# A change to a kernel

A Trainium2 kernel in raw Bass. Each change is traced through the code before it is run; then its result is given, and at the end why.

## The inputs

The reference program's inputs, by name, type and shape:

~~~text
L0_attn_x: float32 [4, 1024, 128]
L0_attn_w_q: float32 [128, 1024]
L0_attn_w_k: float32 [128, 1024]
L0_attn_w_v: float32 [128, 1024]
L0_attn_w_proj: float32 [1024, 128]
L0_attn_b_proj: float32 [128]
L0_attn_ln_gamma: float32 [128]
L0_attn_ln_beta: float32 [128]
L0_ffn_gate_w: float32 [32, 128]
L0_ffn_gate_bias: float32 [32]
L0_ffn_w_gate: float32 [32, 64, 128]
L0_ffn_w_up: float32 [32, 64, 128]
L0_ffn_w_down: float32 [32, 128, 64]
L0_ffn_sh_gate: float32 [128, 128]
L0_ffn_sh_up: float32 [128, 128]
L0_ffn_sh_down: float32 [128, 128]
L1_attn_W_qkv: float32 [128, 384]
L1_attn_b_qkv: float32 [384]
L1_attn_W_out: float32 [128, 128]
L1_attn_b_out: float32 [128]
L1_ffn_Wg: float32 [128, 8]
L1_ffn_bg: float32 [8]
L1_ffn_W1: float32 [8, 128, 512]
L1_ffn_b1: float32 [8, 512]
L1_ffn_W2: float32 [8, 512, 128]
L1_ffn_b2: float32 [8, 128]
L1_ffn_gamma: float32 [128]
L1_ffn_beta: float32 [128]
L2_attn_A_real: float32 [128]
L2_attn_A_imag: float32 [128]
L2_attn_B_real: float32 [128]
L2_attn_B_imag: float32 [128]
L2_attn_C_real: float32 [128]
L2_attn_C_imag: float32 [128]
L2_attn_D: float32 [128]
L2_ffn_w_router: float32 [128, 8]
L2_ffn_b_router: float32 [8]
L2_ffn_w1: float32 [8, 128, 512]
L2_ffn_b1: float32 [8, 512]
L2_ffn_w2: float32 [8, 512, 128]
L2_ffn_b2: float32 [8, 128]
L3_attn_Wq: float32 [128, 256]
L3_attn_bq: float32 [256]
L3_attn_Wk: float32 [128, 256]
L3_attn_bk: float32 [256]
L3_attn_Wv: float32 [128, 256]
L3_attn_bv: float32 [256]
L3_attn_Wg: float32 [128, 256]
L3_attn_bg: float32 [256]
L3_attn_Wo: float32 [256, 128]
L3_attn_bo: float32 [128]
L3_ffn_index_b: int32 [256]
L3_ffn_index_t: int32 [256]
L3_ffn_sw1: float32 [64, 128]
L3_ffn_sb1: float32 [64]
L3_ffn_sw2: float32 [64, 128]
L3_ffn_sb2: float32 [64]
L3_ffn_sw3: float32 [128, 64]
L3_ffn_sb3: float32 [128]
L3_ffn_s_ln_g: float32 [64]
L3_ffn_s_ln_b: float32 [64]
L3_ffn_sg_w: float32 [1, 128]
L3_ffn_sg_b: float32 [1]
L3_ffn_eg_w: float32 [8, 128]
L3_ffn_eg_b: float32 [8]
L3_ffn_exp_bias: float32 [8]
L3_ffn_ew1: float32 [8, 64, 128]
L3_ffn_eb1: float32 [8, 64]
L3_ffn_ew2: float32 [8, 64, 128]
L3_ffn_eb2: float32 [8, 64]
L3_ffn_ew3: float32 [8, 128, 64]
L3_ffn_eb3: float32 [8, 128]
L3_ffn_sel_ln_g: float32 [64]
L3_ffn_sel_ln_b: float32 [64]
~~~

## The kernel

This version passes the check below. Parts that the changes do not touch are left out, as marked.

~~~python
import concourse.bass as bass
from concourse import mybir
from contextlib import ExitStack
F32 = mybir.dt.float32
F16 = mybir.dt.float16
BF16 = mybir.dt.bfloat16
I32 = mybir.dt.int32
U32 = mybir.dt.uint32
ALU = mybir.AluOpType
ACT = mybir.ActivationFunctionType
AX = mybir.AxisListType
P = 128
D = 128
BATCH, SEQ = 4, 1024
TOK = BATCH * SEQ
NT = TOK // P
CH = 512
NCH = TOK // CH
TPC = CH // P
DMA = 16
# ... lines 21 to 24 left out
    def __init__(self, nc, name):
        self.nc, self.name, self.stack, self.sems = nc, name, ExitStack(), []
# ... lines 27 to 33 left out
    def sb(self, name, shape, dt=F32):
        return self.stack.enter_context(self.nc.sbuf_tensor(f"{self.name}_{name}", shape, dt))
    def ps(self, name, shape, dt=F32):
        return self.stack.enter_context(self.nc.psum_tensor(f"{self.name}_{name}", shape, dt))
    def sem(self, name):
        self.sems.append(self.nc.alloc_semaphore(f"{self.name}_{name}"))
        return self.sems[-1]
# ... lines 41 to 43 left out
    def __init__(self, eng, sem):
        self.eng, self.sem, self.n = eng, sem, 0
    def __call__(self, ins, base=0):
# ... lines 47 to 55 left out
        cleared, made = st.sem("cleared"), st.sem("made")
        block = st.block()
        @block.gpsimd
        def _(pool):
            nc.gpsimd.memset(ident[:], 0.0).then_inc(cleared, 1)
            pool.wait_ge(cleared, 1)
            nc.gpsimd.affine_select(out=ident[:], in_=ident[:], compare_op=ALU.not_equal, fill=1.0, base=0,
                                    pattern=[[-1, P]], channel_multiplier=1).then_inc(made, 1)
            pool.wait_ge(made, 1)
class FirstNorm:
    NG = 4
    GT = NT // NG
    def __init__(self, st, nc, ident, x_d, x, xn, xnT, turns):
        self.nc, self.ident, self.x_d, self.x, self.xn, self.xnT, self.turns = nc, ident, x_d, x, xn, xnT, turns
        self.stats, self.moments = st.sb("stats", [P, NT, 6]), st.sb("moments", [P, NT, 2])
        self.var, self.std, self.rstd, self.shift = (st.sb(n, [P, NT]) for n in ("norm_var", "norm_std", "norm_rstd", "norm_shift"))
        self.loaded = [st.sem(f"x_in{g}") for g in range(self.NG)]
        self.step, self.var_ready, self.std_ready, self.xn_ready, self.scale_ready, self.turned, self.evacuated = (
            st.sem(n) for n in ("norm_step", "var_ready", "std_ready", "xn_ready", "scale_ready", "x_turned", "x_evacuated"))
# ... lines 75 to 78 left out
    def load(self, sp):
        for g in range(self.NG):
            sp.dma_start(self.x[:, self.own(g), :], rows(self.x_d)[:, self.own(g), :]).then_inc(self.loaded[g], DMA)
    def begin(self, dve):
        self.dve, self.link = dve, Chain(dve, self.step)
    def statistics(self, g):
        V, c = self.nc.vector, self.own(g)
# ... lines 86 to 94 left out
        V, c = self.nc.vector, self.own(g)
        self.dve.wait_ge(self.std_ready, g + 1)
        self.link(V.reciprocal(self.rstd[:, c], self.std[:, c]))
        V.scalar_tensor_tensor(out=self.shift[:, c].unsqueeze(2), in0=self.moments[:, c, 0:1], scalar=-1.0, in1=self.rstd[:, c].unsqueeze(2),
                               op0=ALU.mult, op1=ALU.mult).then_inc(self.scale_ready, 1)
    def normalise_first(self):
        V = self.nc.vector
# ... lines 102 to 115 left out
    def turn(self, pe, g):
        pe.wait_ge(self.xn_ready, g + 1)
        if g >= 2:
            pe.wait_ge(self.evacuated, g - 1)
        for n, t in enumerate(self.tiles(g)):
            last = self.nc.tensor.transpose(self.turns[g % 2][:, n * P:(n + 1) * P], self.xn[:, t, :], self.ident[:])
        last.then_inc(self.turned, 1)
# ... lines 123 to 161 left out
        half_max, ones = st.sb("half_max", [P, heads, KT, 2]), st.sb("ones", [P, 32])
# ... lines 163 to 171 left out
        small = st.ps("small", [P, CH])
# ... lines 173 to 182 left out
        block = st.block()
# ... lines 184 to 191 left out
        def inputs():
            tokens = [(xnT[:, b * SEQ:(b + 1) * SEQ], [x[:, b * SEQ:(b + 1) * SEQ] for x in x_all], X_SCALE) for b in range(BATCH)]
            return tokens[:1] + [(w_in[:, n, :], [part[:, n, :] for part in w_all], W_SCALE) for n in range(3)] + tokens[1:]
# ... lines 195 to 522 left out
            def turn(i, c, any_before):
                dve.wait_ge(merged, NC * i + c + 1)
                if any_before:
                    dve.wait_ge(shift_out, DMA * BLOCKS * (NC * (i - 1) + c + 1))
                V.transpose(nmaxT[:, c, :], nmax[:, c, :]).then_inc(max_ready, 1)
# ... lines 528 to 592 left out
class NarrowInputs:
    HEADS, R, HG, PAIR = 16, 8, 4, 2
    NP, COL, NG, ROWS = HG // PAIR, P // HG, HEADS // HG, P // PAIR
    Q_PARTS, K_PARTS = (0, 0, 1, 1, 0, 2), (0, 1, 0, 1, 2, 0)
    KT = SEQ // P
    LOADS = 2 * len(Q_PARTS) * PAIR
    FIRST_STORES = 2 * 3 + NG
    STORES = FIRST_STORES
    def __init__(self, ctx, nc, q_d, k_d, v_d):
        self.nc, self.q_d, self.k_d, self.v_d = nc, q_d, k_d, v_d
        sb = lambda name, shape, dt: ctx.enter_context(nc.sbuf_tensor(f"narrow_{name}", shape, dt))
        self.qe, self.ke = (sb(n, [P, 2, self.NP, SEQ], BF16) for n in ("qe", "ke"))
        self.v = sb("v", [P, 2, self.KT, self.HG, self.COL], F32)
        self.late, self.late_v = [sb(f"late{n}", [P, 2, SEQ], BF16) for n in range(3)], sb("late_v", [P, self.KT, D], F32)
        sem = lambda name: nc.alloc_semaphore(f"narrow_{name}")
        self.loaded, self.v_loaded = ([sem(f"{n}{s}") for s in range(2)] for n in ("loaded", "v_loaded"))
        self.filled, self.first_stored, self.stored = sem("filled"), sem("first_stored"), sem("inputs_stored")
# ... lines 610 to 616 left out
    def load(self, sp, i, slot):
        b, g, count = i // self.NG, i % self.NG, self.HG * self.R
        for dst, src, order in ((self.qe, self.q_d, self.Q_PARTS), (self.ke, self.k_d, self.K_PARTS)):
            for blk, part in enumerate(order):
                parts = src[part][bass.ds(g * count, count), bass.ds(b * SEQ, SEQ)].rearrange("(m n r) t -> n r m t", n=self.PAIR, r=self.R)
                for n in range(self.PAIR):
                    row = n * self.ROWS + blk * self.R
                    sp.dma_start(dst[row:row + self.R, slot, :, :], parts[n]).then_inc(self.loaded[slot], DMA)
    def store_late(self, sp):
        cols, width = slice(TOK - SEQ, TOK), self.HG * self.R
        for j, dst in enumerate((self.q_d, self.k_d)):
# ... lines 628 to 638 left out
def narrow_attention_stage(nc, inputs, o_d, l_d, max_d, owner_d, attention, beside):
    R, HG, PAIR, NP, COL, NG, KT = (inputs.R, inputs.HG, inputs.PAIR, inputs.NP, inputs.COL, inputs.NG, inputs.KT)
    STACK = len(inputs.Q_PARTS) * R
    ROWS = inputs.ROWS
# ... lines 643 to 658 left out
    with Stage(nc, "attn1") as st:
        qe, ke, v, loaded, v_loaded, LOADS = inputs.qe, inputs.ke, inputs.v, inputs.loaded, inputs.v_loaded, inputs.LOADS
# ... lines 661 to 672 left out
        peeked, maxed, merged, max_ready, scored, exped, weighed, read_out = (
            st.sem(n) for n in ("peeked", "maxed", "merged", "max_ready", "scored", "exped", "weighed", "read_out"))
        block = st.block()
        SHIFTS = PAIR
        STORES = 2 * HG
        BLOCKS = P // BLK
# ... lines 679 to 739 left out
        def _(pool):
            for c in range(NQ):
                nc.gpsimd.memset(nmax[:, c, :], 0.0).then_inc(cleared, 1)
            for half in range(NQ):
                nc.gpsimd.memset(out[:, half, 0:1], 0.0).then_inc(stored[half], 1)
            def hold(n):
                pool.wait_ge(scored, U * (n // SENDS) + LEAD + n % SENDS * (U - LEAD) // SENDS)
            job.run(pool, nc, hold)
# ... lines 748 to 855 left out
def broadcast_rows(vec, n=P):
    return vec.partition_broadcast(n)
def output_projection(nc, name, o_d, sums_d, scale, w, bias, residual, s, beside=None):
    KH = o_d.shape[0] // P
    with Stage(nc, name) as st:
# ... lines 861 to 869 left out
        projected, summed, biased = st.sem("projected"), st.sem("summed"), st.sem("biased")
        block = st.block()
# ... lines 872 to 878 left out
        def _(pool):
            if job:
                job.run(pool, nc)
        @block.sync
        def _(sp):
            if job:
                job.load(sp)
            sp.dma_start(wt[:], w.rearrange("(k p) d -> p k d", p=P)).then_inc(consts, DMA)
            sp.dma_start(bias_b[:], broadcast_rows(bias)).then_inc(consts, DMA)
            def load(i, slot, first):
                if not first:
                    sp.wait_ge(projected, i - 1)
                sp.dma_start(o[:, slot, :, :], o_d.rearrange("(k p) t -> p k t", p=P)[:, :, bass.ds(i * CH, CH)]
                             ).then_inc(o_loaded[slot], DMA)
                if sums_d is not None:
                    sp.dma_start(sums[:, slot, :, :], sums_d.rearrange("(k p) t -> p k t", p=P)[:, :, bass.ds(i * CH, CH)]
                                 ).then_inc(o_loaded[slot], DMA)
            iterations(sp, load)
# ... lines 897 to 937 left out
def project_and_route_stage(nc, ident, o_d, w, bias, s, xnT, router, router_bias, beside, gated):
# ... lines 939 to 941 left out
    with Stage(nc, "out0") as st:
# ... lines 943 to 945 left out
        wr, wT = st.sb("wr", [E, D]), st.sb("wT", [P, E])
# ... lines 947 to 952 left out
        before = st.sb("before", [P, 8, 8])
# ... lines 954 to 957 left out
        turned_w = st.ps("turned_w", [P, E])
        turned = st.ps("turned", [E, 2, TURN * P])
        job = beside(st)
        consts, projected, biased, summed = (st.sem(n) for n in ("consts", "projected", "biased", "summed"))
        o_loaded = [st.sem(f"o_loaded{n}") for n in range(2)]
        names = ("router_in", "made", "w_turned", "w_ready", "logits", "route_step", "scored", "share_ready", "share_turned", "share_copied", "share_out")
        (router_in, made, w_turned, w_ready, logits, route_step, scored, share_ready, share_turned, share_copied, share_out) = (st.sem(n) for n in names)
        gated_in = st.sem("gated_in")
        block = st.block()
# ... lines 967 to 988 left out
        def _(pool):
            nc.gpsimd.memset(before[:], 1.0).then_inc(made, 1)
            pool.wait_ge(made, 1)
            nc.gpsimd.affine_select(out=before[:], in_=before[:], compare_op=ALU.is_ge, fill=0.0, base=-1,
                                    pattern=[[1, 8], [-1, 8]], channel_multiplier=0).then_inc(made, 1)
            job.square(pool, nc)
# ... lines 995 to 1024 left out
        def _(act):
            job.root(act, nc)
            act.wait_ge(logits, 1)
            nc.scalar.activation(score[:], lg[:], ACT.Sigmoid).then_inc(scored, 1)
            for n in range(NT // TURN):
                act.wait_ge(share_turned, n + 1)
                nc.scalar.activation(share[:, n * TURN * P:(n + 1) * TURN * P], turned[:, n % 2, :], ACT.Copy).then_inc(share_copied, 1)
        @block.vector
        def _(dve):
# ... lines 1034 to 1112 left out
            take(6)
            for k in range(8, job.LOG):
# ... lines 1115 to 1121 stand in the diff
    norm = s_norm or f_norm
    picks = not f_turned and f_d.shape[0] == 2 * TOK
    last_stage = x_out is not None
    with Stage(nc, name) as st:
        f = None if f_turned else st.sb("f", [P, NT, D])
# ... lines 1127 to 1131 left out
        ftp = st.ps("ftp", [P, 2, GT, D]) if f_turned else None
        tp = st.ps("tp", [P, 2, GT * P])
        consts, dve_step, f_tp = st.sem("consts"), st.sem("dve_step"), st.sem("f_tp")
        loaded = [st.sem(f"loaded{g}") for g in range(NG)]
        var_in, std_in, factors_in, normed_in, ready_in = (st.sem(f"{n}_in") for n in ("var", "std", "factors", "normed", "ready"))
# ... lines 1137 to 1142 stand in the diff
        @block.sync
        def _(sp):
            for g in range(NG):
                for j, dst in enumerate((f, f2) if picks else () if f_turned else (f,)):
                    sp.dma_start(dst[:, grp(g), :], rows(f_d[j * TOK:(j + 1) * TOK, :])[:, grp(g), :]).then_inc(loaded[g], DMA)
# ... lines 1148 to 1153 stand in the diff
                    sp.dma_start(rows(x_out)[:, grp(g), :], x[:, grp(g), :]).then_inc(stored, DMA)
                elif xn_d is not None:
                    sp.wait_ge(xn_ready, g + 1)
# ... lines 1157 to 1162 stand in the diff
            link = Chain(dve, dve_step)
            def statistics(n, src, eps, ready):
                for t in range(GT):
                    last = V.bn_stats(stats[:, n, t, :], src[:, t, :])
# ... lines 1167 to 1233 left out
        def _(pe):
            def turn_f(g):
                if g >= 2:
                    pe.wait_ge(gated, g - 1)
                for t in range(GT):
                    last = nc.tensor.transpose(ftp[:, g % 2, t, :], f_d[:, (g * GT + t) * P:(g * GT + t + 1) * P], ident[:])
                last.then_inc(f_tp, 1)
            if f_turned:
                for g in range(2):
                    turn_f(g)
# ... lines 1244 to 1249 stand in the diff
                        pe.wait_ge(evacuated, g - 1)
# ... lines 1251 to 1256 stand in the diff
                act.wait_ge(var_in, g + 1)
                nc.scalar.activation(std[:, 0, :], var[:, 0, :], ACT.Sqrt).then_inc(std_in, 1)
# ... lines 1259 to 1263 left out
            def silu(g):
                if f_turned:
# ... lines 1266 to 1284 left out
            def evacuate(g):
                act.wait_ge(turned, g + 1)
                nc.scalar.activation(xnT[:, g * GT * P:(g + 1) * GT * P], tp[:, g % 2, :], ACT.Copy).then_inc(evacuated, 1)
# ... lines 1288 to 1290 left out
            for g in range(NG):
# ... lines 1292 to 1297 left out
                if not last_stage:
# ... lines 1299 to 1306 stand in the diff
    def __init__(self, ctx, nc, weights, share_d):
        self.HT = 17
        self.nc, self.weights, self.share_d = nc, weights, share_d
        self.raw = ctx.enter_context(nc.sbuf_tensor("gated_raw", [P, 3, self.HT, P], F32))
        self.powers = ctx.enter_context(nc.sbuf_tensor("gated_powers", [P, SsmPowers.KEPT, SEQ], F32))
        self.stored = nc.alloc_semaphore("powers_stored")
    def load(self, sp, loaded):
        w_gate, w_up, w_down, sh_gate, sh_up, sh_down = self.weights
        for n, (src, sh) in enumerate(((w_gate, sh_gate), (w_up, sh_up), (w_down, sh_down))):
            own = self.raw[:, n, 0:self.HT - 1, :]
            if n < 2:
                sp.dma_start(own, src.rearrange("(k e) i h -> (e i) k h", e=2)).then_inc(loaded, DMA)
# ... lines 1319 to 1321 left out
def gated_experts_stage(nc, ident, xnT, gated, fT):
# ... lines 1323 to 1333 left out
    with Stage(nc, "experts0") as st:
# ... lines 1335 to 1346 left out
        first_up, second_up, w_turned, w_high, w_split, x_high, x_split = (
            st.sem(n) for n in ("first_up", "second_up", "w_turned", "w_high", "w_split", "x_high", "x_split"))
        block = st.block()
# ... lines 1350 to 1354 left out
        def piece(n):
# ... lines 1356 to 1372 left out
        def _(pe):
# ... lines 1374 to 1384 left out
            def product(out, ws, cols, xs, own, start, stop):
# ... lines 1386 to 1488 left out
class ExpertWeights:
    LOADS, OTHERS = 1, 2
    UNROLL = 4
    def __init__(self, ctx, nc, name, weights_d, blocks):
        self.weights_d, self.blocks = weights_d, blocks
        E, _, F = weights_d[0].shape
        sb = lambda n, shape, dt=F32: ctx.enter_context(nc.sbuf_tensor(f"{name}_{n}", shape, dt))
        self.w1, self.w2, self.b2 = sb("w1", [P, self.UNROLL, F]), sb("w2", [P, E * F]), sb("b2", [P, E * D])
        self.raw_b1, self.expert = sb("raw_b1", [E * F // P, P]), sb("expert", [1, blocks], I32)
        self.x = sb("x", [P, self.UNROLL, ROW])
    def load(self, sp, loaded):
        w2_d = self.weights_d[2]
        sp.dma_start(self.w2[:].rearrange("p (k d) -> p k d", d=D), w2_d.rearrange("e (k p) d -> p (e k) d", p=P)).then_inc(loaded, DMA)
# ... lines 1502 to 1520 left out
class RowScatter:
    def __init__(self, st, held, send_d, share_d, xs_d, weights, blank_d=None):
        self.held, self.send_d, self.share_d, self.xs_d, self.weights, self.blank_d = held, send_d, share_d, xs_d, weights, blank_d
# ... lines 1524 to 1526 left out
        self.loaded, self.sent, self.weights_in = st.sem("send_loaded"), st.sem("sent"), st.sem("weights_in")
# ... lines 1528 to 1532 left out
    def load(self, sp):
        sp.dma_start(self.send[:], self.send_d[:]).then_inc(self.loaded, DMA)
        sp.dma_start(self.share[:], self.share_d[:]).then_inc(self.loaded, DMA)
# ... lines 1536 to 1552 left out
    def copy(self, nc):
        nc.scalar.activation(self.rows[:, :, 0:D], self.held[:], ACT.Copy).then_inc(self.copied, 1)
# ... lines 1555 to 1580 left out
    def __init__(self, ctx, nc, o_d, sums_d, inv_d, scale, w, bias, s):
        self.nc, self.o_d, self.sums_d, self.inv_d, self.scale, self.w, self.bias, self.s = nc, o_d, sums_d, inv_d, scale, w, bias, s
        self.heads = sums_d.shape[0]
        assert TOK == P // self.heads * CH
        sb = lambda n, shape: ctx.enter_context(nc.sbuf_tensor(f"project_{n}", shape, F32))
        self.o, self.wt, self.bias_b = sb("o", [P, TOK]), sb("wt", [P, D]), sb("bias", [P, D])
        self.EARLY_STORES = 2 * NarrowInputs.HG * (BATCH - 1) * NarrowInputs.NG
    def within(self, st):
        self.inv, self.sums = st.sb("attn_inv", [P, NCH, CH]), st.sb("attn_sums", [P, CH])
        self.sums_in, self.inv_out, self.o_in, self.inverted, self.scaled, self.divided, self.projected, self.summed = (
            st.sem(n) for n in ("sums_in", "inv_out", "o_in", "inverted", "scaled", "divided", "proj_done", "proj_summed"))
        self.inv_in = [st.sem(f"inv_in{n}") for n in range(NCH)]
        return self
# ... lines 1594 to 1602 left out
    def load(self, sp):
        own = slice(TOK - SEQ, TOK)
        sp.dma_start(self.sums[:], self.pieces(self.sums_d)).then_inc(self.sums_in, DMA)
        sp.dma_start(self.o[:, own], self.o_d[:, own]).then_inc(self.o_in, DMA)
# ... lines 1607 to 1615 left out
        V = self.nc.vector
# ... lines 1617 to 1638 left out
def sorted_experts_stage(nc, name, ident, xs_d, weights, y_d, job=None):
    E = 8
    F = 4 * D
    FT = F // P
# ... lines 1643 to 1662 left out
        loaded, w1_in = ([st.sem(f"{n}{u}") for u in range(UNROLL)] for n in ("loaded", "w1_in"))
        if job:
            job.within(st)
        block = st.block()
# ... lines 1667 to 1830 left out
def column(vec):
    return vec.rearrange("(p a) -> p a", a=1)
# ... lines 1833 to 1849 left out
        score, shifted, mask, hot, weight, rank, place, place2 = (
            st.sb(n, full) for n in ("score", "shifted", "mask", "hot", "weight", "rank", "place", "place2"))
        pair, pair2 = st.sb("pair", four), st.sb("pair2", four)
        before = st.sb("before", [P, E, E])
        earlier, ones = st.sb("earlier", [P, P]), st.sb("ones", [P, P])
# ... lines 1855 to 1862 left out
        ps = st.ps("ps", [P, SLOTS, CH])
# ... lines 1864 to 1866 left out
        w_in, consts, filled, high, rested, middle, low, v_ready, stored = (st.sem(n) for n in names)
        names = ("router_in", "built", "zero_made", "zeroed", "logits", "shifted_ready", "exped", "route_step", "mask_ready", "counted",
                 "maps_ready", "maps_stored")
        (router_in, built, zero_made, zeroed, logits, shifted_ready, exped, route_step, mask_ready, counted, maps_ready, maps_stored) = (
            st.sem(n) for n in names)
        block = st.block()
        def part(n, j, start, width):
            return parts[n][:, j, start:start + width] if start < EARLY else later.late[n][:, j, start - EARLY:start - EARLY + width]
# ... lines 1875 to 2117 left out
    def __init__(self, st, A_r, A_i, B_r, B_i, C_r, C_i, kept_d, kept, stored):
        self.vecs, self.kept_d, self.kept, self.stored = (A_r, A_i, B_r, B_i, C_r, C_i), kept_d, kept, stored
        self.par, self.cols = st.sb("par", [P, 6]), st.sb("cols", [P, 13])
        self.turns, self.turn_tmp = st.sb("turns", [P, 3, self.LOG]), st.sb("turn_tmp", [P, 3])
        self.tmp, self.tmp2 = st.sb("tmp", [P, SEQ]), st.sb("tmp2", [P, SEQ])
        self.par_in, self.step, self.squared, self.rooted, self.finished = (
            st.sem(n) for n in ("par_in", "step", "squared", "rooted", "finished"))
        self.based, self.turn_step, self.turned, self.doubled = (st.sem(n) for n in ("based", "turn_step", "turned", "doubled"))
    def load(self, sp):
        for n, vec in enumerate(self.vecs):
            sp.dma_start(self.par[:, n:n + 1], column(vec)).then_inc(self.par_in, DMA)
# ... lines 2129 to 2138 left out
        self.dve, self.V, self.link = dve, nc.vector, Chain(dve, self.step)
        V, link = self.V, self.link
# ... lines 2141 to 2189 left out
        last = self.V.tensor_tensor(self.sn, self.sn, self.t, ALU.mult)
# ... lines 2191 to 2195 left out
    def turn(self, part, k):
        return self.turns[:, part, k:k + 1]
    def square(self, pool, nc):
        G, link = nc.gpsimd, Chain(pool, self.turn_step)
# ... lines 2200 to 2219 left out
        V, link, n = self.V, self.link, 1 << k
# ... lines 2221 to 2225 left out
        link(V.scalar_tensor_tensor(out=Er[:, n:2 * n], in0=Ei[:, 0:n], scalar=nsn, in1=tmp[:, 0:n], op0=ALU.mult, op1=ALU.add))
        last = V.scalar_tensor_tensor(out=Ei[:, n:2 * n], in0=Er[:, 0:n], scalar=sn, in1=tmp2[:, 0:n], op0=ALU.mult, op1=ALU.add)
# ... lines 2228 to 2233 left out
        V, link, tmp, tmp2 = self.V, self.link, self.tmp, self.tmp2
        Er, Ei, Wr, Wi = (self.kept[:, n, :] for n in range(4))
        link(V.tensor_scalar(tmp[:], Er, self.wr, None, ALU.mult))
        link(V.scalar_tensor_tensor(out=Wr, in0=Ei, scalar=self.nwi, in1=tmp[:], op0=ALU.mult, op1=ALU.add))
        link(V.tensor_scalar(tmp2[:], Ei, self.wr, None, ALU.mult))
        V.scalar_tensor_tensor(out=Wi, in0=Er, scalar=self.wi, in1=tmp2[:], op0=ALU.mult, op1=ALU.add).then_inc(self.finished, 1)
def combine_and_send_stage(nc, ident, x, s, f_d, f_norm, xnT, w, bias, blocks, xs_d, weights, powers_d, skip):
    NG = 4
    GT = NT // NG
# ... lines 2243 to 2247 left out
    wide = [P, GT, D]
# ... lines 2249 to 2257 left out
        score, shifted, mask, weight, keep, rank, place = (
            st.sb(n, each) for n in ("score", "shifted", "mask", "weight", "keep", "rank", "place"))
# ... lines 2260 to 2583 left out
class RoutedInputs:
    LOADS = 13
    def __init__(self, ctx, nc, index_b, index_t, sg_w, sg_b, eg_w, eg_b, exp_bias, ew1, eb1, ew2, eb2, ew3, eb3, ln_g, ln_b):
        sb = lambda n, shape, dt=F32: ctx.enter_context(nc.sbuf_tensor(f"chosen_{n}", shape, dt))
        self.M, E, H = index_b.shape[0] // P, 8, 64
        M, F, FT = self.M, E * H, E * H // P
# ... lines 2590 to 2605 left out
    def load(self, sp, index_in, inputs_in):
        for m in range(self.M):
            for dst, src in ((self.ib, self.index_b), (self.it, self.index_t)):
                sp.dma_start(dst[:, m:m + 1], column(src[m * P:(m + 1) * P])).then_inc(index_in, DMA)
        for dst, src in self.pairs:
            sp.dma_start(dst, src).then_inc(inputs_in, DMA)
    def number(self, V, link, row_ready):
# ... lines 2613 to 2615 left out
            link(V.tensor_tensor(f[:], f[:], self.neg[:], ALU.add))
        link(V.scalar_tensor_tensor(out=self.fb[:], in0=self.fb[:], scalar=float(SEQ), in1=self.ft[:], op0=ALU.mult, op1=ALU.add))
# ... lines 2618 to 2654 stand in the diff
        pmix = st.ps("pmix", [P, HALF, BATCH * P])
# ... lines 2656 to 2668 stand in the diff
        uses = lambda n: PIECES + FILLS * n
        x_b = xnT[:].rearrange("d (b t) -> d b t", b=BATCH)
        KV, SUM, GATE = 1, 5, 7
        bank_of = lambda base, at: piece[:, (base + at) % 2, :]
        @block.sync
        def _(sp):
# ... lines 2675 to 2684 stand in the diff
                own = slice(g * TPC, (g + 1) * TPC)
                sp.wait_ge(y_copied, g + 1)
                sp.dma_start(rows(f_d)[:, own, :], y[:, own, :]).then_inc(stored, DMA)
            sp.wait_ge(stored, DMA * NCH)
# ... lines 2689 to 2707 stand in the diff
            pool.wait_ge(gathered, DMA * chosen.M)
        @block.tensor
        def _(pe):
            mm = nc.tensor.matmul
            def project(n, p, at, base):
                bank = bank_of(base, at)
                if base + at >= 2:
                    pe.wait_ge(emptied, base + at - 1)
# ... lines 2716 to 2742 left out
            def body(n, first, final):
# ... lines 2744 to 2772 left out
                if not final:
                    for m in range(2):
# ... lines 2775 to 2779 left out
                        last.then_inc(filled, 1)
# ... lines 2781 to 2787 left out
                if first:
                    pe.wait_ge(out_in, 2 * DMA)
                pe.wait_ge(m_copied, n + 1)
                for b in range(BATCH):
# ... lines 2792 to 2817 stand in the diff
            project_group(NCH - 1)
        @block.scalar
        def _(act):
            def take_kT(n, base):
                act.wait_ge(filled, base + 1)
                nc.scalar.activation(kT[:, n % 2, :], bank_of(base, 0), ACT.Copy).then_inc(emptied, 1)
            def sigmoid(n):
                act.wait_ge(emptied, uses(n))
                nc.scalar.activation(gate[:, n % 2, :, :], gate[:, n % 2, :, :], ACT.Sigmoid).then_inc(sig_done, 1)
            def squash(g):
                act.wait_ge(biased, g + 1)
                nc.scalar.activation(a[:, g % 2, :, :], full[:, g % 2, :, 0:H], ACT.Sigmoid).then_inc(squashed, 1)
# ... lines 2830 to 2839 left out
            def body(n, first, final):
# ... lines 2841 to 2848 left out
                nc.scalar.activation(prob[:], sc[:], ACT.Exp).then_inc(exped, 1)
# ... lines 2850 to 2857 left out
                nc.scalar.activation(mixedT[:].rearrange("p h t -> p (h t)"), pmix[:].rearrange("p h t -> p (h t)"), ACT.Copy
                                     ).then_inc(m_copied, 1)
# ... lines 2860 to 2876 stand in the diff
            keep_group(NCH - 1)
        @block.vector
        def _(dve):
            V = nc.vector
            wide = [P, BATCH, P]
            four = [P, TPC, H]
            link = Chain(dve, step)
            def take_kv(n, b, at, base):
                dve.wait_ge(filled, base + at + 1)
                if b == 0:
                    dve.wait_ge(emptied, base + at)
# ... lines 2888 to 2911 left out
            def body(n, first, final):
# ... lines 2913 to 2936 left out
                if not final:
                    for m in range(2):
                        dve.wait_ge(filled, uses(n) + SUM + m + 1)
                        own = state[:, 2 * m:2 * m + 2, :]
                        V.tensor_tensor(own, bank_of(uses(n), SUM + m).rearrange("p (b e) -> p b e", b=2), own, ALU.add).then_inc(emptied, 1)
                    for j in range(2):
                        take_gate(n + 1, j, GATE + j, uses(n))
                normalise(n)
# ... lines 2945 to 2964 stand in the diff
                if n == 0:
                    dve.wait_ge(index_in, 2 * chosen.M * DMA)
                    chosen.number(V, link, row_ready)
def routed_ffn_stage(nc, ident, f_d, chosen):
    M = chosen.M
    E, H = 8, 64
    F = E * H
    FT = F // P
    with Stage(nc, "routed") as st:
        x, raw, gr, gbias, xbias, b12, b3, gamma, beta = (chosen.x, chosen.raw, chosen.gr, chosen.gbias, chosen.xbias, chosen.b12, chosen.b3,
# ... lines 2975 to 2978 left out
        w3 = st.sb("w3", [P, FT, D])
        gw, ones = st.sb("gw", [P, E + 1]), st.sb("ones", [1, P])
# ... lines 2981 to 2988 left out
        zT, hotT = st.sb("zT", [P, M, FT, P]), st.sb("hotT", [E, M, P])
        turn = st.ps("turn", [P, 2, CH])
# ... lines 2991 to 3000 left out
        def _(pool):
# ... lines 3002 to 3004 left out
            nc.gpsimd.affine_select(out=before[:], in_=before[:], compare_op=ALU.is_ge, fill=0.0, base=-1,
                                    pattern=[[1, E], [-1, E]], channel_multiplier=0).then_inc(made, 1)
# ... lines 3007 to 3013 left out
        def _(pe):
            mm = nc.tensor.matmul
            T = nc.tensor.transpose
# ... lines 3017 to 3055 left out
        def _(act):
            copy = lambda o, i: nc.scalar.activation(o, i, ACT.Copy).then_inc(copied, 1)
# ... lines 3058 to 3075 left out
        def _(dve):
# ... lines 3077 to 3103 left out
            wide, me = [P, M * E, H], lambda t: t[:].rearrange("p m e h -> p (m e) h")
# ... lines 3105 to 3124 left out
def recurrent_block_kernel(nc, a, out):
    def scratch(name, shape, dt=F32):
        return nc.dram_tensor(name, shape, dt).ap()
    def inputs(prefix, names):
        return [a[prefix + n] for n in names.split()]
    xn = scratch("xn", [TOK, D])
    f = scratch("f", [TOK, D])
    BLOCKS = 2 * TOK // P + 8
    sorted_x, picked = scratch("sorted_x", [BLOCKS * P, ROW]), [scratch(f"picked{n}", [2 * TOK, D]) for n in range(2)]
    send = scratch("send", [P, 2, NT], I32)
    pick_weight, owner = scratch("pick_weight", [P, 2, NT]), scratch("owner", [1, BLOCKS], I32)
    with ExitStack() as ctx:
        ident = ctx.enter_context(nc.sbuf_tensor("identity", [P, P], F32))
        xnT = ctx.enter_context(nc.sbuf_tensor("xnT", [P, TOK], F32))
# ... lines 3139 to 3157 left out
        with ExitStack() as held:
# ... lines 3159 to 3162 left out
            attention = DividedProjection(held, nc, o1, sums1, scratch("inv1", [16, TOK]), D ** -0.5, a["L1_attn_W_out"],
                                          a["L1_attn_b_out"], s)
            narrow_attention_stage(nc, first, o1, sums1, scratch("max1", [2, 2, 16, P], BF16), owner, attention,
                                   lambda st: RowScatter(st, s, send, pick_weight, sorted_x, weights, picked[1]))
            sorted_experts(1, weights, attention)
        ROOM = 5 * TOK // 4 // P
        with ExitStack() as held:
            weights = ExpertWeights(held, nc, "experts2", inputs("L2_ffn_", "w1 b1 w2 b2"), ROOM)
            combine_and_send_stage(nc, ident, x, s, picked[0], (a["L1_ffn_gamma"], a["L1_ffn_beta"], 1e-5), xnT,
# ... lines 3172 to 3183 stand in the diff
    import numpy as _np
    import concourse.bacc as _bacc
# ... lines 3186 to 3189 left out
    for name, value in inputs.items():
# ... lines 3191 to 3196 left out
~~~

## The check

Each version is built for the chip and then run in the instruction-level simulator with its race detector on. The run must end, and the outputs must be finite and agree with the reference within bounds. A version can fail by a data race, a semaphore race, a deadlock, NaN or inf, wrong values, a read of memory that it has not written, or a refusal by the build. The simulator fills memory that was never written with NaN and refuses most reads of bytes that still belong to an earlier tile.

## Change 1, to the kernel above

~~~diff
--- before.py
+++ after.py
@@ -1115,7 +1115,7 @@
                 job.double(dve, k)
             job.weigh()
             take(7)
-def combine_stage(nc, name, ident, x, s, s_norm, f_d, f_turned, f_norm, x_out, xn_d, xnT):
+def combine_stage(nc, name, ident, x, s, s_norm, f_d, f_turned, f_norm, x_out, xn_d, xnT, linear=None):
     NG = 4
     GT = NT // NG
     wide = [P, GT, D]
@@ -1137,6 +1137,8 @@
         var_x, std_x, factors_x, xn_ready = (st.sem(n) for n in ("var_x", "std_x", "factors_x", "xn_ready"))
         summed, gated, x_ready = (st.sem(n) for n in ("summed", "gated", "x_ready"))
         turned, evacuated, stored = (st.sem(n) for n in ("turned", "evacuated", "stored"))
+        if linear:
+            linear.within(st)
         block = st.block()
         grp = lambda g: slice(g * GT, (g + 1) * GT)
         into = lambda g: (s if s_norm else f)[:, grp(g), :]
@@ -1148,6 +1150,8 @@
                 if g == 0 and norm:
                     for t, v in zip((gamma, beta), norm[:2]):
                         sp.dma_start(t[:], broadcast_rows(v)).then_inc(consts, DMA)
+            if linear:
+                linear.load(sp)
             for g in range(NG):
                 if last_stage:
                     sp.wait_ge(x_ready, g + 1)
@@ -1157,6 +1161,16 @@
                     sp.dma_start(rows(xn_d)[:, grp(g), :], s[:, grp(g), :]).then_inc(stored, DMA)
             if last_stage or xn_d is not None:
                 sp.wait_ge(stored, DMA * NG)
+        if linear:
+            @block.gpsimd
+            def _(pool):
+                linear.fold(pool)
+                for g in range(NG):
+                    pool.wait_ge(evacuated, g + 1)
+                    if g:
+                        pool.wait_ge(linear.ones, g)
+                    nc.gpsimd.memset(xnT[0:1, g * GT * P:(g + 1) * GT * P], 1.0).then_inc(linear.ones, 1)
+                pool.wait_ge(linear.ones, NG)
         @block.vector
         def _(dve):
             V = nc.vector
@@ -1244,6 +1258,8 @@
             for g in range(NG):
                 if f_turned and g + 2 < NG:
                     turn_f(g + 2)
+                if linear and g == NG - 1:
+                    linear.turn(pe, ident)
                 if not last_stage:
                     pe.wait_ge(xn_ready, g + 1)
                     if g >= 2:
@@ -1251,6 +1267,8 @@
                     for t in range(GT):
                         last = nc.tensor.transpose(tp[:, g % 2, t * P:(t + 1) * P], s[:, g * GT + t, :], ident[:])
                     last.then_inc(turned, 1)
+            if linear:
+                linear.join(pe)
         @block.scalar
         def _(act):
             def first_norm(g):
@@ -1299,8 +1317,84 @@
                     if g:
                         evacuate(g - 1)
                     norm_x(g)
+            if linear:
+                linear.copy(act)
             if not last_stage:
                 evacuate(NG - 1)
+            if linear:
+                linear.copy_joined(act)
+class LinearInputs:
+    DH, H, LOADS = 256, 64, 20
+    def __init__(self, ctx, nc, Wq, bq, Wk, bk, Wv, bv, Wg, bg, sw1, sb1, sw2, sb2, sw3, sb3, ln_g, ln_b):
+        sb = lambda n, shape: ctx.enter_context(nc.sbuf_tensor(f"linear_{n}", shape, F32))
+        self.nc, DH, H = nc, self.DH, self.H
+        self.w = sb("w", [P, 4 * DH])
+        self.w12, self.w3, self.affine, self.zT = sb("w12", [P, 2 * H]), sb("w3", [H + 1, D]), sb("affine", [H, 2]), sb("zT", [H + 1, CH])
+        self.mask, self.state = sb("mask", [P, BATCH, P]), sb("state", [P, BATCH, DH])
+        self.weights, self.biases = (Wq, Wk, Wv, Wg), (bq, bk, bv, bg)
+        self.inner = (sw1, sb1, sw2, sb2, sw3, sb3, ln_g, ln_b)
+    def within(self, st):
+        DH, H = self.DH, self.H
+        self.w_first, self.b_row, self.wT = st.sb("w_first", [P, 4 * DH]), st.sb("b_row", [1, 4 * DH]), st.sb("wT", [P, 4, P])
+        self.raw12, self.raw3, self.b12 = st.sb("raw12", [P, D]), st.sb("raw3", [P, H]), st.sb("b12", [P, 1])
+        self.folded = st.sb("folded", [P, D])
+        self.wide, self.small = st.ps("wide", [P, 4, P]), st.ps("small", [P, 3, P])
+        names = ("loaded", "made", "shifted", "all_folded", "all_turned", "all_copied", "joined", "ones")
+        self.loaded, self.made, self.shifted, self.all_folded, self.all_turned, self.all_copied, self.joined, self.ones = (st.sem(f"linear_{n}") for n in names)
+    def load(self, sp):
+        DH, H = self.DH, self.H
+        sw1, sb1, sw2, sb2, sw3, sb3, ln_g, ln_b = self.inner
+        row = lambda v: v.rearrange("(a n) -> a n", a=1)
+        part = lambda t, n: t[:, n * DH:(n + 1) * DH]
+        pairs = [(part(self.w, n), v) for n, v in enumerate(self.weights)]
+        pairs += [(part(self.w_first, n), broadcast_rows(v[0:1, :].rearrange("a n -> (a n)"))) for n, v in enumerate(self.weights)]
+        pairs += [(part(self.b_row, n), row(v)) for n, v in enumerate(self.biases)]
+        pairs += [(self.raw12[0:H, :], sw1), (self.raw12[H:2 * H, :], sw2), (self.raw3[:], sw3), (self.b12[0:H, :], column(sb1)),
+                  (self.b12[H:2 * H, :], column(sb2)), (self.affine[:, 0:1], column(ln_g)), (self.affine[:, 1:2], column(ln_b)),
+                  (self.w3[H:H + 1, :], row(sb3))]
+        for dst, src in pairs:
+            sp.dma_start(dst, src).then_inc(self.loaded, DMA)
+    def fold(self, pool):
+        G = self.nc.gpsimd
+        G.memset(self.zT[self.H:self.H + 1, :], 1.0).then_inc(self.made, 1)
+        pool.wait_ge(self.made, 1)
+        G.memset(self.state[:], 0.0).then_inc(self.made, 1)
+        pool.wait_ge(self.made, 2)
+        G.memset(self.mask[:], 0.0).then_inc(self.made, 1)
+        pool.wait_ge(self.made, 3)
+        G.affine_select(out=self.mask[:], in_=self.mask[:], compare_op=ALU.is_ge, fill=-1e30, base=0, pattern=[[0, BATCH], [-1, P]],
+                        channel_multiplier=1).then_inc(self.made, 1)
+        pool.wait_ge(self.made, 4)
+        pool.wait_ge(self.loaded, self.LOADS * DMA)
+        G.tensor_tensor(self.w[:], self.w[:], self.w_first[:], ALU.subtract).then_inc(self.shifted, 1)
+        pool.wait_ge(self.shifted, 1)
+        G.tensor_tensor(self.folded[:], self.raw12[:], self.raw12[:, 0:1].to_broadcast([P, D]), ALU.subtract).then_inc(self.shifted, 1)
+        pool.wait_ge(self.shifted, 2)
+        G.tensor_copy(self.w[0:1, :], self.b_row[:]).then_inc(self.all_folded, 1)
+        pool.wait_ge(self.all_folded, 1)
+        G.tensor_copy(self.folded[:, 0:1], self.b12[:]).then_inc(self.all_folded, 1)
+        pool.wait_ge(self.all_folded, 2)
+    def turn(self, pe, ident):
+        T, H = self.nc.tensor, self.H
+        pe.wait_ge(self.all_folded, 2)
+        for n in range(4):
+            T.transpose(self.wide[:, n, :], self.w[:, n * P:(n + 1) * P], ident[:])
+        T.transpose(self.small[:, 0, :], self.folded[:], ident[:])
+        T.transpose(self.small[0:H, 1, :], self.raw3[:], ident[:]).then_inc(self.all_turned, 1)
+    def copy(self, act):
+        S, H = self.nc.scalar, self.H
+        act.wait_ge(self.all_turned, 1)
+        S.activation(self.wT[:], self.wide[:], ACT.Copy).then_inc(self.all_copied, 1)
+        S.activation(self.w12[:], self.small[:, 0, :], ACT.Copy)
+        S.activation(self.w3[0:H, :], self.small[0:H, 1, :], ACT.Copy)
+    def join(self, pe):
+        pe.wait_ge(self.all_copied, 1)
+        for h in range(2):
+            last = self.nc.tensor.matmul(self.small[:, 2, :], self.wT[:, 2 + h, :], self.wT[:, h, :], start=(h == 0), stop=(h == 1))
+        last.then_inc(self.joined, 1)
+    def copy_joined(self, act):
+        act.wait_ge(self.joined, 1)
+        self.nc.scalar.activation(self.w[:, self.DH + P:2 * self.DH], self.small[:, 2, :], ACT.Copy)
 class GatedInputs:
     LOADS = 6
     NSEL = 16
@@ -2618,37 +2712,29 @@
         V.tensor_copy(self.row[:], self.fb[:]).then_inc(row_ready, 1)
     def at(self, m):
         return bass.IndirectOffsetOnAxis(ap=self.row[:, m:m + 1].bitcast(U32), axis=0)
-def linear_and_shared_stage(nc, ident, xnT, Wq, bq, Wk, bk, Wv, bv, Wg, bg, Wo, bo, s, sw1, sb1, sw2, sb2, sw3, sb3, ln_g, ln_b, f_d, chosen, xn_d):
+def linear_and_shared_stage(nc, ident, xnT, linear, Wo, bo, s, f_d, chosen, xn_d):
     DH = 256
     HALF = DH // P
     NCHUNK = SEQ // P
     PIECES = 7
     FILLS = PIECES + 2
     H = 64
-    WHO = range(4)
     KV_COLS = slice(DH + P, 3 * DH)
     A_COLS, G_COLS = slice(DH + P, 2 * DH), slice(3 * DH, 4 * DH)
     with Stage(nc, "linattn") as st:
-        w, w_first, b_row = st.sb("w", [P, 4 * DH]), st.sb("w_first", [P, 4 * DH]), st.sb("b_row", [1, 4 * DH])
-        wT, wo, bo_b = st.sb("wT", [P, 2 * HALF, P]), st.sb("wo", [P, HALF, D]), st.sb("bo_b", [P, D])
-        mask = st.sb("mask", [P, BATCH, P])
+        w, w12, w3, affine, zT, mask, state = linear.w, linear.w12, linear.w3, linear.affine, linear.zT, linear.mask, linear.state
+        wo, bo_b = st.sb("wo", [P, HALF, D]), st.sb("bo_b", [P, D])
         kT = st.sb("kT", [P, 2, BATCH * P])
         kv = st.sb("kv", [P, 2, BATCH, P + DH])
         gate = st.sb("gate", [P, 2, BATCH, DH])
         sc, prob, probT = (st.sb(n, [P, BATCH, P]) for n in ("sc", "prob", "probT"))
         nmax, total = st.sb("nmax", [P, BATCH]), st.sb("total", [P, BATCH])
-        state = st.sb("state", [P, BATCH, DH])
         mixed = st.sb("mixed", [P, BATCH, DH])
         mixedT = st.sb("mixedT", [P, HALF, BATCH * P])
-        raw12, raw3 = st.sb("raw12", [P, D]), st.sb("raw3", [P, H])
-        w12, w3 = st.sb("w12", [P, 2 * H]), st.sb("w3", [H + 1, D])
-        b12, b12_first = st.sb("b12", [P, 1]), st.sb("b12_first", [P, 1])
-        affine = st.sb("affine", [H, 2])
         full = st.sb("full", [P, 2, TPC, 2 * H])
         a, z = (st.sb(n, [P, 2, TPC, H]) for n in ("a", "z"))
         sq = st.sb("sq", [P, TPC, H])
         mean, var, std = (st.sb(n, [P, TPC]) for n in ("mean", "var", "std"))
-        zT = st.sb("zT", [H + 1, CH])
         y = st.sb("y", [P, NT, D])
         piece = st.ps("piece", [P, 2, CH])
         pout = st.ps("pout", [P, BATCH, DH])
@@ -2656,13 +2742,13 @@
         pscore, pturn = (pmix[:, h, :].rearrange("p (b t) -> p b t", b=BATCH) for h in range(HALF))
         hid = st.ps("hid", [P, TPC, 2 * H])
         late = st.ps("late", [P, TPC, P])
-        names = ("weights_in", "folded", "inner_folded", "turned_w", "turned_copied", "joined", "joined_copied", "row_made", "out_in", "made", "filled", "emptied", "scored", "shifted", "exped", "step", "p_ready", "p_turned",
+        names = ("out_in", "filled", "emptied", "scored", "shifted", "exped", "step", "p_ready", "p_turned",
                  "p_copied", "crossed", "sig_done", "gated", "m_turned", "m_copied", "out_ready", "out_copied")
-        (weights_in, folded, inner_folded, turned_w, turned_copied, joined, joined_copied, row_made, out_in, made, filled, emptied, scored, shifted, exped, step, p_ready, p_turned, p_copied, crossed,
+        (out_in, filled, emptied, scored, shifted, exped, step, p_ready, p_turned, p_copied, crossed,
          sig_done, gated, m_turned, m_copied, out_ready, out_copied) = (st.sem(n) for n in names)
-        names = ("raw_in", "bias_in", "ones_made", "w_turned", "w_copied", "hidden", "biased", "squashed", "var_ready", "std_ready",
+        names = ("hidden", "biased", "squashed", "var_ready", "std_ready",
                  "z_ready", "z_turned", "z_copied", "y_ready", "y_copied", "stored")
-        (raw_in, bias_in, ones_made, w_turned, w_copied, hidden, biased, squashed, var_ready, std_ready, z_ready, z_turned, z_copied,
+        (hidden, biased, squashed, var_ready, std_ready, z_ready, z_turned, z_copied,
          y_ready, y_copied, stored) = (st.sem(n) for n in names)
         index_in, inputs_in, row_ready, gathered = (st.sem(n) for n in ("index_in", "inputs_in", "row_ready", "gathered"))
         block = st.block()
@@ -2675,10 +2761,6 @@
             def load(ready, *pairs):
                 for dst, src in pairs:
                     sp.dma_start(dst, src).then_inc(ready, DMA)
-            part = lambda t, n: t[:, n * DH:(n + 1) * DH]
-            load(weights_in, *((part(w, n), v) for n, v in enumerate((Wq, Wk, Wv, Wg))))
-            load(weights_in, *((part(w_first, n), broadcast_rows(v[0:1, :].rearrange("a n -> (a n)"))) for n, v in enumerate((Wq, Wk, Wv, Wg))))
-            load(weights_in, *((part(b_row, n), v.rearrange("(a n) -> a n", a=1)) for n, v in enumerate((bq, bk, bv, bg))))
             load(out_in, (wo[:], Wo.rearrange("(h p) d -> p h d", p=P)), (bo_b[:], broadcast_rows(bo)))
             chosen.load(sp, index_in, inputs_in)
             for g in range(NCH):
@@ -2689,19 +2771,6 @@
             sp.wait_ge(inputs_in, DMA * chosen.LOADS)
         @block.gpsimd
         def _(pool):
-            for dst, src in ((raw12[0:H, :], sw1), (raw12[H:2 * H, :], sw2), (raw3[:], sw3)):
-                pool.dma_start(dst, src).then_inc(raw_in, DMA)
-            nc.gpsimd.memset(xnT[0:1, :], 1.0).then_inc(row_made, 1)
-            nc.gpsimd.memset(zT[H:H + 1, :], 1.0).then_inc(ones_made, 1)
-            pool.wait_ge(ones_made, 1)
-            nc.gpsimd.memset(state[:], 0.0).then_inc(made, 1)
-            nc.gpsimd.memset(mask[:], 0.0).then_inc(made, 1)
-            for dst, src in ((b12[0:H, :], column(sb1)), (b12[H:2 * H, :], column(sb2)), (affine[:, 0:1], column(ln_g)),
-                             (affine[:, 1:2], column(ln_b)), (w3[H:H + 1, :], sb3.rearrange("(a n) -> a n", a=1))):
-                pool.dma_start(dst, src).then_inc(bias_in, DMA)
-            pool.wait_ge(made, 2)
-            nc.gpsimd.affine_select(out=mask[:], in_=mask[:], compare_op=ALU.is_ge, fill=-1e30, base=0,
-                                    pattern=[[0, BATCH], [-1, P]], channel_multiplier=1).then_inc(made, 1)
             pool.wait_ge(row_ready, 1)
             for m in range(chosen.M):
                 pool.indirect_dma_start(out=chosen.x[:, m, :], out_offset=None, in_=xn_d[:, :], in_offset=chosen.at(m)).then_inc(gathered, DMA)
@@ -2792,26 +2861,9 @@
                     for h in range(HALF):
                         last = mm(pturn[:, b, :], mixedT[:, h, b * P:(b + 1) * P], wo[:, h, :], start=(h == 0), stop=(h == HALF - 1))
                 last.then_inc(out_ready, 1)
-            pe.wait_ge(inner_folded, 1)
-            nc.tensor.transpose(late[:, 0, :], raw12[:], ident[:]).then_inc(w_turned, 1)
-            nc.tensor.transpose(late[0:H, 1, :], raw3[:], ident[:]).then_inc(w_turned, 1)
-            pe.wait_ge(folded, 1)
-            for n in range(2 * HALF):
-                last = nc.tensor.transpose(piece[:, 0, n * P:(n + 1) * P], w[:, n * P:(n + 1) * P], ident[:])
-            last.then_inc(turned_w, 1)
-            pe.wait_ge(turned_copied, 1)
-            for h in range(HALF):
-                last = mm(piece[:, 1, 0:P], wT[:, HALF + h, :], wT[:, h, :], start=(h == 0), stop=(h == HALF - 1))
-            last.then_inc(joined, 1)
-            pe.wait_ge(row_made, 1)
-            pe.wait_ge(w_copied, 2)
             hide(0)
-            pe.wait_ge(joined_copied, 1)
             for p in range(PIECES):
                 project(0, p, p, 0)
-            pe.wait_ge(made, 3)
-            pe.wait_ge(bias_in, 5 * DMA)
-            pe.wait_ge(ones_made, 1)
             for n in range(NCHUNK):
                 body(n, n == 0, n == NCHUNK - 1)
             turn_group(NCH - 1)
@@ -2860,17 +2912,9 @@
                 if not final:
                     sigmoid(n + 1)
                     squash(n + 1)
-            act.wait_ge(w_turned, 2)
-            nc.scalar.activation(w12[:], late[:, 0, :], ACT.Copy).then_inc(w_copied, 1)
-            nc.scalar.activation(w3[0:H, :], late[0:H, 1, :], ACT.Copy).then_inc(w_copied, 1)
-            act.wait_ge(turned_w, 1)
-            nc.scalar.activation(wT[:].rearrange("p n d -> p (n d)"), piece[:, 0, :], ACT.Copy).then_inc(turned_copied, 1)
-            act.wait_ge(joined, 1)
-            nc.scalar.activation(w[:, A_COLS], piece[:, 1, 0:P], ACT.Copy).then_inc(joined_copied, 1)
             take_kT(0, 0)
             squash(0)
             sigmoid(0)
-            act.wait_ge(bias_in, 5 * DMA)
             for n in range(NCHUNK):
                 body(n, n == 0, n == NCHUNK - 1)
             copy_group(NCH - 1)
@@ -2945,20 +2989,11 @@
                 dve.wait_ge(out_ready, n + 1)
                 own = s[:].rearrange("p (b n) d -> p b n d", b=BATCH)[:, :, n, :]
                 V.tensor_tensor(own, pturn, bo_b[:].unsqueeze(1).to_broadcast([P, BATCH, D]), ALU.add).then_inc(out_copied, 1)
-            dve.wait_ge(weights_in, 3 * len(WHO) * DMA)
-            link(V.tensor_tensor(w[:], w[:], w_first[:], ALU.subtract))
-            V.tensor_copy(w[0:1, :], b_row[:]).then_inc(folded, 1)
-            dve.wait_ge(raw_in, 3 * DMA)
-            dve.wait_ge(bias_in, 5 * DMA)
-            link(V.tensor_copy(b12_first[:], raw12[:, 0:1]))
-            link(V.tensor_scalar(raw12[:], raw12[:], b12_first[:], None, ALU.subtract))
-            V.tensor_copy(raw12[:, 0:1], b12[:]).then_inc(inner_folded, 1)
             add_bias(0)
             for b in range(BATCH):
                 take_kv(0, b, KV + b, 0)
             for j in range(2):
                 take_gate(0, j, 5 + j, 0)
-            dve.wait_ge(made, 3)
             dve.wait_ge(out_in, 2 * DMA)
             for n in range(NCHUNK):
                 body(n, n == 0, n == NCHUNK - 1)
@@ -3172,12 +3207,13 @@
                                    *inputs("L2_ffn_", "w_router b_router"), ROOM, sorted_x[0:ROOM * P, :], weights, powers,
                                    a["L2_attn_D"])
             sorted_experts(2, weights)
-        combine_stage(nc, "mix2", ident, x, s, None, picked[1], False, None, None, xn, xnT)
         with ExitStack() as held:
+            linear = LinearInputs(held, nc, *inputs("L3_attn_", "Wq bq Wk bk Wv bv Wg bg"),
+                                  *inputs("L3_ffn_", "sw1 sb1 sw2 sb2 sw3 sb3 s_ln_g s_ln_b"))
+            combine_stage(nc, "mix2", ident, x, s, None, picked[1], False, None, None, xn, xnT, linear=linear)
             chosen = RoutedInputs(held, nc, *inputs(
                 "L3_ffn_", "index_b index_t sg_w sg_b eg_w eg_b exp_bias ew1 eb1 ew2 eb2 ew3 eb3 sel_ln_g sel_ln_b"))
-            linear_and_shared_stage(nc, ident, xnT, *inputs("L3_attn_", "Wq bq Wk bk Wv bv Wg bg Wo bo"), s,
-                                    *inputs("L3_ffn_", "sw1 sb1 sw2 sb2 sw3 sb3 s_ln_g s_ln_b"), f, chosen, xn)
+            linear_and_shared_stage(nc, ident, xnT, linear, *inputs("L3_attn_", "Wo bo"), s, f, chosen, xn)
             routed_ffn_stage(nc, ident, f, chosen)
         combine_stage(nc, "mix3", ident, x, s, None, f, False, None, out.rearrange("b t d -> (b t) d"), None, None)
 def kernel(**inputs):
~~~

### Trace

1. Hunks in order.
- a. `combine_stage` gains `linear=None`.
- b. `linear.within(st)`: SBUF `w_first`, `b_row`, `wT`, `raw12`, `raw3`, `b12`, `folded`; PSUM `wide` [P,4,P], `small` [P,3,P]; eight semaphores.
- c. SP: `linear.load(sp)` before the stores, DMAs on `loaded`.
- d. Pool block: `fold`, then memsets of `xnT[0:1, group g]`; `evacuated`, `ones`.
- e. PE: `linear.turn` at g = 3, `linear.join` at the end.
- f. ACT: `linear.copy` before `evacuate(3)`, `copy_joined` after.
- g. Class `LinearInputs`, holding `w`, `w12`, `w3`, `affine`, `zT`, `mask`, `state` across stages.
- h. `linear_and_shared_stage`: buffers come from `linear`; weight loads, pool setup, PE, ACT and DVE prologues and their semaphores go.
- i. Caller: mix2 moves inside `held` with `linear=linear`.

2. DMA count. `pairs` holds 4 + 4 + 4 + 8 = 20 entries and `LOADS = 20`. `pool.wait_ge(self.loaded, self.LOADS * DMA)` waits for 320, the full total, so no partial count meets it. All transfers are fp32 to fp32, with no cast on the SP queue.

3. PSUM space in mix2. `f_turned` is False, so `ftp` is None. `tp` is 2 × 8 × 128 × 4 B = 8 KiB, four banks. `wide` is 4 × 128 × 4 = 2048 B, one bank's worth. `small` is 3 × 128 × 4 = 1536 B, which fits one bank. The printed total is 11776 B of 16384. All three slices of `small` (bytes 0–511, 512–1023, 1024–1535) follow a 2048-byte tensor, so they lie in a single bank. Lines 1127 to 1131 are left out, so neither the PSUM nor the SBUF total can be completed.

4. Pool chain in `fold`. Each instruction increments and is waited for before the next: `made` 1, 2, 3, 4, then `shifted` 1, 2, then `all_folded` 1, 2. `w - w_first` completes (`shifted` 1) before row 0 is replaced by `b_row`. `folded = raw12 - raw12[:, 0:1]` goes to a separate tensor, so the broadcast column is not overwritten while read. `folded[:, 0:1] = b12` follows `shifted` 2. Every operand is in SBUF, as GpSimd requires. The values match the removed DVE code.

5. Row of ones in `xnT`. For g = 0 the pool waits `evacuated` ≥ 1 and writes columns 0–1023; for g = 2 it waits ≥ 3 and writes 2048–3071; for g = 3 it waits ≥ 4 and writes 3072–4095. `evacuate(g)` writes exactly `xnT[:, g * GT * P:(g + 1) * GT * P]` and is the printed incrementer of `evacuated`. The pool's overwrite is thus behind ACT's write of the same group. `ones` runs 1 to 4 with a wait each time. Any reader of `xnT` inside mix2 would be in left-out lines.

6. Deadlock? PE at g = 3 waits `all_folded` 2, which depends only on the loads, and SP issues those before any store wait. PE then waits `xn_ready` 4 and `evacuated` 2. ACT's loop runs `evacuate(0..2)` and `norm_x(3)` before `linear.copy` waits `all_turned`. ACT then runs `evacuate(3)` on `turned` 4, which PE gives before `join`. `join` waits `all_copied` 1, and `copy_joined` waits `joined` 1. Each wait has its producer earlier in the chain, so there is no cycle.

7. `turn` against `copy`. `all_turned` is attached to the last of six transposes. The Trainium skill's page "TensorE: Matmul & The Clock Gate" states that matmuls start and end in program order, so the one increment covers `wide` and `small[:, 0:2]`. `small[0:H, 1, :]` from `raw3` [128, 64] has shape [64, 128], and only those 64 partitions are read. ACT's reads come after these writes.

8. `copy` against `join`. ACT issues three copies:
- `S.activation(self.wT[:], self.wide[:], ACT.Copy).then_inc(self.all_copied, 1)`
- `S.activation(self.w12[:], self.small[:, 0, :], ACT.Copy)`, no increment
- `S.activation(self.w3[0:H, :], self.small[0:H, 1, :], ACT.Copy)`, no increment

PE runs `pe.wait_ge(self.all_copied, 1)` and then `matmul(self.small[:, 2, :], self.wT[:, 2 + h, :], self.wT[:, h, :], ...)`. The wait covers the first copy, which is what the operands need. Does anything place the matmul after the second and third copies?
PE's other waits between `turn` and `join` are `xn_ready` 4 and `evacuated` 2. `evacuated` reached 2 at `evacuate(1)`, before `linear.copy`. `xn_ready` 4 rests on `norm_x(3)` and DVE work, also ahead of `linear.copy`. `evacuate(3)` follows the copies on ACT, but PE never waits for `evacuated` 4.
In the other direction, the second and third copies wait only for `all_turned`, not for `joined`.
So PE's write of bytes 1024–1535 on partitions 0–127 is unordered with ACT's reads of bytes 0–511 (partitions 0–127) and 512–1023 (partitions 0–63) of the same bank. The Trainium skill's page "PSUM — Partial Sum Buffer" states that a TensorE write and a ScalarE read in one bank × quadrant collide even at disjoint columns, and that guards go by bank, not by address. PE is released by the end of the `wT` copy, and ACT's second copy simply comes next after that copy in ACT's queue. This is a bank conflict.

9. The removed code kept these apart: the weight transposes sat in `late`, the joined product in `piece[:, 1, 0:P]`, another tensor. Packing them into `small` is what creates the pair in step 8.

10. Values of the product. `start=(h == 0)` clears written-bits over the bank, not data, so slices 0 and 1 keep their contents. Operands `wT[:, 2 + h]`, `wT[:, h]` equal the old ones with `HALF` = 2. The destination `DH + P:2 * DH` = 384:512 equals `A_COLS`.

11. `copy_joined` writes `w[:, 384:512]`. The transpose n = 3 read those columns before `all_turned`, and the pool wrote them before `all_folded`. Its read of `small[:, 2, :]` follows `joined` 1, attached to the last matmul. That access is ordered.

12. Waits removed from the later stage: `inner_folded`, `folded`, `turned_copied`, `row_made`, `w_copied`, `joined_copied`, `made`, `bias_in`, `ones_made`, `weights_in`, `raw_in`, `w_turned`, `turned_w`, `joined`. All guarded data now produced in mix2. The copies into `w12`, `w3` and `w` carry no increment and rely on the stage ending, whose lines (27 to 33) are left out. `out_in` is still waited for on PE and DVE. `zT` row 64, `state`, `mask`, `affine` and `w3` row 64 are all written in mix2 under the held names.

13. Weighing. Counts, values, first writes and wait cycles close. Space and GpSimd operand legality show no printed violation, though a refusal by the build would come first if left-out allocations overflow. The missing order in step 8 exists on every schedule, since no semaphore links the two copies out of `small` to the `join` matmul. The forecast is a data race in the form of a PSUM bank conflict on `small`.

Verdict before the run: it fails with a data race (chance of passing: 22 in 100).

### Result

The version failed with a data race.

~~~text
PsumBankConflict: PSUM bank conflict (core 0): PE WRITE(mix2_small) and the earlier Activation READ(mix2_small) both use PSUM bank 5, partitions 0-31, and nothing orders them: the earlier instruction is Activation instruction #3028 and engine PE is only synchronized with Activation instructions through #3026.
Prior Instruction I-21909 : ACT Activation out=[dt.float32@linear_w3_set:[[128, 64], [1, 128]]] in=[dt.float32@mix2_small_set+128:[[384, 64], [1, 128]], 0, 1, 0] func=ActivationFunctionType.Copy 
Current Instruction I-21842 :  PE Matmult wait:S[mix2_linear_all_copied]>=1 out=[dt.float32@mix2_small_set+256:[[384, 128], [1, 128]]] in=[dt.float32@mix2_wT_set:[[512, 128], [1, 128]], dt.float32@mix2_wT_set+256:[[512, 128], [1, 128]]] start_tensor_calc=True stop_tensor_calc=False tile_size=(128, 128) tile_position=(0, 0) 
~~~

## Trying a fix

Step 8 found this. The prior Activation instruction #3028 writes `linear_w3`, so it is the third copy; PE is synchronized only through #3026, the `wT` copy that `all_copied` counts. The bank 5 write is the first `join` matmul. `join` has to wait for all three copies.

~~~diff
--- before.py
+++ after.py
@@ -1386,8 +1386,8 @@
         act.wait_ge(self.all_turned, 1)
         S.activation(self.wT[:], self.wide[:], ACT.Copy).then_inc(self.all_copied, 1)
-        S.activation(self.w12[:], self.small[:, 0, :], ACT.Copy)
-        S.activation(self.w3[0:H, :], self.small[0:H, 1, :], ACT.Copy)
+        S.activation(self.w12[:], self.small[:, 0, :], ACT.Copy).then_inc(self.all_copied, 1)
+        S.activation(self.w3[0:H, :], self.small[0:H, 1, :], ACT.Copy).then_inc(self.all_copied, 1)
     def join(self, pe):
-        pe.wait_ge(self.all_copied, 1)
+        pe.wait_ge(self.all_copied, 3)
         for h in range(2):
             last = self.nc.tensor.matmul(self.small[:, 2, :], self.wT[:, 2 + h, :], self.wT[:, h, :], start=(h == 0), stop=(h == 1))
~~~

The count of 3 needs every copy, so both reads of `small` end before the first `join` matmul. No cycle arises: the copies wait only for `all_turned` and precede `copy_joined` on ACT. No tensor or semaphore is added. The remaining risk is a fault hidden behind this one, in left-out lines or at the stage boundary, where the write of `w` in `copy_joined` relies on the stage's end. Chance of passing: 87 in 100.

The patched version passed the check.

The pass confirms that waiting for three copies removes the conflict and that no second fault shows in the simulator; the patched version was not run on a chip. The patch cures the fault. It gives up the overlap of the `join` matmuls with the `w12` and `w3` copies. A separate PSUM tensor in another bank for the product would be another place to mend. The forecast's remark on the stage's end rests on left-out lines.

## Why change 1 failed

The deciding rule comes from the Trainium skill's page "PSUM — Partial Sum Buffer": two engines in one bank × quadrant at once collide even at disjoint columns, so the guard goes by bank.

Before the change, the transposes of `raw12` and `raw3` went to `late` and the product to `piece[:, 1, 0:P]`, so no copy out of `late` shared a tensor with it.

On a chip an overlap would raise `PSUM_COLLISION` and could give `w12` or `w3` wrong data (not run).

The trace in hindsight. Step 8 decided it, and its finding holds.

Step 9 is too broad on one point: only the transposes of `raw12` and `raw3` sat in `late`, while the four transposes of `w` went to `piece[:, 0, :]`, whose copy PE awaited through `turned_copied`. Its conclusion stands.

Step 3's sums hold: 8192 + 2048 + 1536 = 11776 B. Its single-bank claim assumed bank-aligned placement; the message confirms the shared bank for slices 1 and 2. The result settles the doubt about space, since the build succeeded. Steps 5, 6 and 12 rested on left-out lines: readers of `xnT`, the producer of `xn_ready`, and the stage end. The patched version keeps those lines and passed, so the simulator finds no fault there. The trace named no second fault.

To carry over. When a change packs several results into one PSUM bank, check that each later matmul into it is ordered, by its own wait or a chain of waits, after the earlier ScalarE and VectorE accesses to that bank in the quadrants it writes, not only after the copy that produces its operands. Otherwise give the matmul output a tensor in another bank.
